# A change to a kernel

A Trainium2 kernel in Tile for eight cores. Each change is traced through the code before it is run; then its result is given, and at the end why.

## The inputs

From the reference program:

~~~python
kernel_name = 'mk_vit_tower_d1_tok_img256_e98e00'
~~~

The reference program's inputs, by name, type and shape, before any split over the cores:

~~~text
x: bfloat16 [4, 64, 512, 64]
L0_tok_W: bfloat16 [256, 1152]
L0_attn_Wq: bfloat16 [256, 256]
L0_attn_bq: bfloat16 [256]
L0_attn_Wk: bfloat16 [256, 256]
L0_attn_bk: bfloat16 [256]
L0_attn_Wv: bfloat16 [256, 256]
L0_attn_bv: bfloat16 [256]
L0_attn_decay: bfloat16 [256]
L0_attn_ln1_g: bfloat16 [256]
L0_attn_ln1_b: bfloat16 [256]
L0_attn_W1: bfloat16 [1024, 256]
L0_attn_b1: bfloat16 [1024]
L0_attn_W2: bfloat16 [256, 1024]
L0_attn_b2: bfloat16 [256]
L0_attn_ln2_g: bfloat16 [256]
L0_attn_ln2_b: bfloat16 [256]
L0_ffn_router_w: bfloat16 [8, 256]
L0_ffn_w1: bfloat16 [8, 256, 256]
L0_ffn_b1: bfloat16 [8, 256]
L0_ffn_w2: bfloat16 [8, 256, 256]
L0_ffn_b2: bfloat16 [8, 256]
~~~

## The kernel

This version passes the check below. Parts that the changes do not touch are left out, as marked.

~~~python
import ml_dtypes
import numpy as np
import concourse.bass as bass
from concourse import mybir
BF = mybir.dt.bfloat16
F32 = mybir.dt.float32
ACTF = mybir.ActivationFunctionType
ALU = mybir.AluOpType
ENG = mybir.EngineType
GROUPS = [list(range(8))]
EPS = 1e-5
NCH = 4
EVEN = [("r", 0), ("r", 2), ("r", 4), ("r", 6), ("r", 8), ("i", 2), ("i", 4), ("i", 6)]
ODD = [("r", 1), ("r", 3), ("r", 5), ("r", 7), ("i", 1), ("i", 3), ("i", 5), ("i", 7)]
def input_shard_spec():
    return {"x": (("core_a", "core_b"), None, None, "hbm")}
def _table():
    items = EVEN + ODD
    co = np.zeros((2, 64, 8, 4, 2), np.float32)
    for ch in range(8):
        for a in range(2):
            kind, f = items[2 * ch + a]
            for r in range(4):
                for h in range(2):
                    th = 2 * np.pi * f * (h * 4 + r) / 16
                    co[a, :, ch, r, h] = (np.cos(th) if kind == "r" else -np.sin(th)) / 4
    return np.concatenate([np.eye(128, dtype=np.float32), co.reshape(128, 64)], 1).astype(ml_dtypes.bfloat16)
class Sched:
    LAT = 150.0
    def __init__(self, tags):
        self.ops, self.last_w, self.readers, self.users, self.tag_of = [], {}, {}, {}, {}
        self.tags = tags
        self.bonus = 0.0
    def add(self, eng, dur, emit, r=(), w=(), alloc=None, post=0.0):
        k = len(self.ops)
        alloc = [] if alloc is None else [alloc] if not isinstance(alloc, list) else alloc
        for key, tag in alloc:
            self.tag_of[key] = tag
            w = list(w) + [key]
        preds = set()
        for key in r:
            preds.update(self.last_w.get(key, ()))
            if key in self.tag_of:
                self.users.setdefault(key, []).append(k)
            self.readers.setdefault(key, []).append(k)
        for key in w:
            preds.update(self.last_w.get(key, ()))
            preds.update(self.readers.get(key, ()))
            if key in self.tag_of:
                self.users.setdefault(key, []).append(k)
            self.last_w[key] = [k]
            self.readers[key] = []
        preds.discard(k)
        self.ops.append(dict(eng=eng, dur=dur, emit=emit, preds=preds, alloc=alloc, post=post, bonus=self.bonus, w=list(w)))
    def run(self, t0=0.0, free0=None, win=120.0):
        ops = self.ops
# ... lines 57 to 62 left out
        for k in range(n - 1, -1, -1):
            o = ops[k]
            prio[k] = o["dur"] + o["post"] + max((prio[s] + self.LAT for s in succ[k]), default=0.0)
        npred = [len(o["preds"]) for o in ops]
        ready = [t0] * n
        avail = {k for k in range(n) if npred[k] == 0}
        free = dict(free0 or {})
        slots = {t: [t0] * b for t, b in self.tags.items()}
        left = {key: len(set(u)) for key, u in self.users.items()}
# ... lines 72 to 77 left out
        while avail:
            best = {}
            starts = {}
            for k in avail:
# ... lines 82 to 88 left out
                best[e] = min(best.get(e, 1e18), s)
            assert starts, ("no slot can become free", [(ops[k]["eng"], ops[k]["alloc"]) for k in avail], {t: [k for k in left if self.tag_of[k] == t and 0 < left[k] < len(set(self.users[k]))] for t in slots if not slots[t]})
            eng = min(best, key=lambda e: best[e])
            cand = [k for k in starts if ops[k]["eng"] == eng and starts[k] <= best[eng] + win]
# ... lines 93 to 99 left out
            for key in uses[k]:
                left[key] -= 1
                rel[key] = max(rel[key], f + o["post"] + self.LAT)
                if left[key] == 0:
                    slots[self.tag_of[key]].append(rel[key])
            avail.discard(k)
            out.append((s, k))
            for x in succ[k]:
                lat = (60.0 if eng != "PE" else 0.0) if ops[x]["eng"] == eng else self.LAT
                ready[x] = max(ready[x], f + o["post"] + lat)
                npred[x] -= 1
                if npred[x] == 0:
                    avail.add(x)
        assert len(out) == n
        self.out = out
        out.sort(key=lambda a: (a[0], a[1]))
        for _, k in out:
            ops[k]["emit"]()
        return free
def kernel(tc, ins, outs):
    nc = tc.nc
    out = outs[0]
    x = ins["x"]
    pe, act, dve, pool, sp = nc.tensor, nc.scalar, nc.vector, nc.gpsimd, nc.sync
    import contextlib
    with contextlib.ExitStack() as es:
        const = es.enter_context(tc.sbuf_pool(name="const", bufs=1))
        small = es.enter_context(tc.sbuf_pool(name="small", bufs=4))
        PS = {"mm": 2, "tr": 2, "tk": 2, "mo": 2}
        psum_cm = contextlib.ExitStack()
        psp = {t: psum_cm.enter_context(tc.psum_pool(name="psa_" + t, bufs=b)) for t, b in PS.items()}
        early_cm = tc.sbuf_pool(name="early", bufs=1)
        early = early_cm.__enter__()
        def etile(shape, dt, name, **kw):
            return early.tile(shape, dt, name=name, **kw)
        def ctile(shape, dt, name):
            return const.tile(shape, dt, name=name)
        T = {}
        def ps(key, tag, shape, dt):
            T[key] = psp[tag].tile(shape, dt, name="p_" + tag, tag=tag)
            return T[key]
        tab = ctile([128, 192], BF, "tab")
        tab_d = nc.inline_tensor(_table(), name="own_tab")
        sp.dma_start(out=tab[:], in_=tab_d[:, :])
        ident = tab[:, 0:128]
        wtok = etile([128, 2, 1152], BF, "wtok")
        for a in range(2):
            (act, sp)[a].dma_start(out=wtok[:, a], in_=ins["L0_tok_W"][a * 128:(a + 1) * 128, :])
        xst = etile([128, 64, 4, 32], BF, "xst")
        xs = etile([128, 4, 4, 17, 32], BF, "xs")
        xv = x[0].rearrange("c (m h r) v -> h c m (r v)", h=2, r=4)
        vrow = etile([48, 128], BF, "vrow")
        vecs = [("decay", "L0_attn_decay", 2), ("g1", "L0_attn_ln1_g", 2), ("be1", "L0_attn_ln1_b", 2),
                ("bk", "L0_attn_bk", 2), ("bv", "L0_attn_bv", 2), ("bq", "L0_attn_bq", 2),
# ... lines 154 to 157 left out
        for nm, key, n in vecs:
            vcol[nm] = row
            src = ins[key]
            src = (src.rearrange("e f -> (e f)") if len(src.shape) == 2 else src).rearrange("(a p) -> a p", p=128)
            pool.dma_start(out=vrow[row:row + n, :], in_=src)
            row += n
        NV = row
        wnat = {}
        for q in range(4):
            for h in range(2):
                (sp if h == 0 else act).dma_start(
                    out=xst[h * 64:(h + 1) * 64, q * 16:(q + 1) * 16].rearrange("c m r v -> c m (r v)"),
                    in_=xv[h, :, q * 16:(q + 1) * 16])
            if q < 3:
                nm = ("Wk", "Wv", "Wq")[q]
                wnat[nm] = etile([128, 2, 256], BF, nm + "n")
                sp.dma_start(out=wnat[nm][:], in_=ins["L0_attn_" + nm].rearrange("(a p) k -> p a k", p=128))
        xe = ctile([128, 32], BF, "xe")
        for h in range(2):
            sp.dma_start(out=xe[h * 64:(h + 1) * 64], in_=x[0, :, 511, :])
        rwn = etile([8, 256], BF, "rwn")
        sp.dma_start(out=rwn[:], in_=ins["L0_ffn_router_w"][:, :])
        w1n = etile([128, 8, 256], BF, "w1n")
        sp.dma_start(out=w1n[:], in_=ins["L0_attn_W1"].rearrange("(a p) k -> p a k", p=128))
        w2n = etile([128, 2, 1024], BF, "w2n")
        sp.dma_start(out=w2n[:], in_=ins["L0_attn_W2"].rearrange("(a p) k -> p a k", p=128))
        b2row = ctile([1, 256], BF, "b2row")
        sp.dma_start(out=b2row[:], in_=ins["L0_attn_b2"].rearrange("(o k) -> o k", o=1))
        eb2 = ctile([8, 256], BF, "eb2")
        sp.dma_start(out=eb2[:], in_=ins["L0_ffn_b2"][:, :])
        ew1 = ctile([128, 8, 2, 256], BF, "ew1")
        ew2 = ctile([128, 8, 2, 256], BF, "ew2")
        sp.dma_start(out=ew1[:], in_=ins["L0_ffn_w1"].rearrange("e (a p) k -> p e a k", p=128))
        sp.dma_start(out=ew2[:], in_=ins["L0_ffn_w2"].rearrange("e (a p) k -> p e a k", p=128))
        hq = ctile([128, NCH, 4, 256], BF, "hq")
        rho = ctile([128, NCH, 4], F32, "rho")
        su1 = ctile([128, NCH, 4], F32, "su1")
        mu0 = ctile([128, NCH, 4], F32, "mu0")
        qd = ctile([128, 2, 2048], BF, "qd")
        rl = ctile([128, 2, 2048], BF, "rl")
        cprev = ctile([128, 2, 32], F32, "cprev")
        w1T = ctile([128, 16, 128], BF, "w1T")
        w2T = ctile([128, 16, 128], BF, "w2T")
        rwT = ctile([128, 2, 8], BF, "rwT")
        vec = ctile([128, 48], F32, "vec")
        ones = ctile([1, 128], BF, "ones")
        mhalf = ctile([128, 8], F32, "mhalf")
        ident_f = ctile([128, 128], F32, "ident_f")
        hT = etile([128, 2, 2048], BF, "hT")
        qP = etile([128, 2, 2048], BF, "qP")
        mem = etile([128, 2, NCH, 512], F32, "mem")
        wqkv = {nm: etile([128, 4, 128], BF, nm + "T") for nm in ("Wk", "Wv", "Wq")}
        dlo = etile([128, 2, 64], F32, "dlo")
        dhi = etile([128, 2, 33], F32, "dhi")
        dec = etile([128, 2, 512], F32, "dec")
        zrow = etile([128, 64], F32, "zrow")
        wp = etile([128, 2, 16, 64], BF, "wp")
        wT = etile([128, 8, 256], BF, "wT")
        kmat = etile([128, 64, 64], BF, "kmat")
        weff = etile([128, 4, 2, 256], BF, "weff")
        cl = etile([128, 2, 33], F32, "cl")
        csend = etile([2, 128], F32, "csend")
        cbuf = etile([2, 9, 128], F32, "cbuf")
        crecv = ctile([2, 8, 128], F32, "crecv")
        csel = etile([2, 128], F32, "csel")
        carry = etile([128, 2], F32, "carry")
        def V(nm, i):
            return vec[:, vcol[nm] + i:vcol[nm] + i + 1]
        def chunk_of(t, m, j):
            return t[:, m, j * 512:(j + 1) * 512]
        def seg(t, m, j):
            return chunk_of(t, m, j).rearrange("p (v nl i) -> p i nl v", nl=4, i=4)
        def n4(ap):
            return ap.rearrange("p (i nl v) -> p i nl v", i=4, nl=4)
        S = Sched(dict(PS, kT=3, kv=3, vT=3))
        X_AT = {0: 17600.0, 1: 21000.0, 2: 24400.0, 3: 27500.0}
        def arrive(key, t):
            S.add("dma_" + key, t, lambda: None, w=[key])
        arrive("tab", 2800.0)
        arrive("W", 4200.0)
        arrive("vrow", 14000.0)
        for q in range(4):
            arrive("x%d" % q, 7500.0 + 3400.0 * q)
        for i, nm in enumerate(("Wk", "Wv", "Wq")):
            arrive(nm, 9000.0 + 3400.0 * i)
        arrive("late", 20000.0)
        arrive("late2", 24000.0)
        def c_misc():
            dve.memset(ones[:], 1.0)
            dve.memset(mhalf[:], -0.5)
            dve.memset(zrow[:], 0.0)
            dve.memset(dhi[:, :, 0:1], 1.0)
            dve.memset(cl[:, :, 0:1], 0.0)
            dve.memset(cbuf[:, 0], 0.0)
        S.add("DVE", 500.0, c_misc, w=["misc"])
        S.add("DVE", 200.0, lambda: dve.tensor_copy(ident_f[:], ident), r=["tab"], w=["identf"])
        def mk_kmat(lo, hi, e):
            idx = tab[:, 0:64]
            e.tensor_tensor(out=kmat[:, lo:hi], in0=tab[:, 128 + lo:128 + hi].unsqueeze(2).to_broadcast([128, hi - lo, 64]),
                            in1=fold[:].unsqueeze(1).to_broadcast([128, hi - lo, 64]), op=ALU.mult)
        fold = etile([128, 64], BF, "fold")
        S.add("DVE", 100.0, lambda: dve.tensor_add(fold[:], tab[:, 0:64], tab[:, 64:128]), r=["tab"], w=["fold"])
        for g in range(4):
            eng, e, d = ("DVE", dve, 1150.0) if g in (0, 2) else ("Pool", pool, 1900.0)
            S.add(eng, d, lambda g=g, e=e: mk_kmat(g * 16, (g + 1) * 16, e), r=["tab", "fold"], w=["kmat%d" % g])
        wv = wtok[:].rearrange("p a (k c) -> p a k c", c=64)
        def mk_wp(par):
            for a in range(2):
                if par == 0:
                    dve.tensor_copy(wp[:, a, 0:5], wv[:, a, 0:9:2])
                    dve.tensor_copy(wp[:, a, 5:8], wv[:, a, 11:16:2])
                else:
                    act.copy(wp[:, a, 8:12], wv[:, a, 1:8:2])
                    act.copy(wp[:, a, 12:16], wv[:, a, 10:17:2])
        S.add("DVE", 700.0, lambda: mk_wp(0), r=["W"], w=["wp0"])
        S.add("ACT", 1700.0, lambda: mk_wp(1), r=["W"], w=["wp1"])
        def evac(eng, o, i):
            (act.copy if eng == "ACT" else dve.tensor_copy)(o, i)
        def tr4(name, dst, blocks, rkeys, wkey, eng):
            n = len(blocks)
            def f(name=name):
                pt = ps(name, "tr", [128, 4, 128], BF)
                for k, b in enumerate(blocks):
                    pe.transpose(pt[:, k], b, ident)
            S.add("PE", 70.0 * n, f, r=rkeys + ["tab"], alloc=(name, "tr"))
            S.add(eng, 478.0 if eng == "ACT" else 663.0, lambda: evac(eng, dst, T[name][:, 0:n].rearrange("p a b -> p (a b)")),
                  r=[name], w=[wkey])
        for c2 in range(4):
# ... lines 286 to 293 left out
        for rp in range(2):
            for par in range(2):
                def f(rp=rp, par=par):
                    p = ps(("we", rp, par), "mm", [128, 2, 256], F32)
                    for k in range(2):
                        for c in range(4):
                            ch = par * 4 + c
                            r = rp * 2 + k
                            pe.matmul(p[:, k], lhsT=kmat[:, (ch * 4 + r) * 2:(ch * 4 + r) * 2 + 2].rearrange("p h c -> p (h c)"),
                                      rhs=wT[:, ch], start=c == 0, stop=c == 3)
                S.add("PE", 1400.0, f, r=["wT%d" % (2 * par), "wT%d" % (2 * par + 1), "kmat%d" % (2 * par), "kmat%d" % (2 * par + 1)],
                      alloc=(("we", rp, par), "mm"))
            def g(rp=rp):
                sA[rp] = etile([128, 2, 256], F32, "sA%d" % rp)
                act.copy(sA[rp][:], T["we", rp, 0][:])
            S.add("ACT", 478.0, g, r=[("we", rp, 0)], w=["sA%d" % rp])
            for s in range(2):
                S.add("DVE", 663.0, lambda rp=rp, s=s: (dve.tensor_add if s == 0 else dve.tensor_sub)(
                    weff[:, rp * 2:rp * 2 + 2, s], sA[rp][:], T["we", rp, 1][:]),
                    r=["sA%d" % rp, ("we", rp, 1)], w=["weff%d%d" % (rp, s)])
        WEFF = ["weff%d%d" % (a, b) for a in range(2) for b in range(2)]
        def f():
            p = ps("vtr", "tr", [128, 48], BF)
            pe.transpose(p[:, 0:NV], vrow[0:NV, :], tab[0:NV, 0:NV])
        S.add("PE", 70.0, f, r=["vrow", "tab"], alloc=("vtr", "tr"))
        S.add("DVE", 120.0, lambda: dve.tensor_copy(vec[:, 0:NV], T["vtr"][:, 0:NV]), r=["vtr"], w=["vec"])
        def mk_dec():
            for m in range(2):
                dve.tensor_copy(dec[:, m], V("decay", m).to_broadcast([128, 512]))
                dve.memset(dec[:, m].rearrange("p (v n) -> p v n", n=16)[:, :, 0:1], 0.0)
        S.add("DVE", 1000.0, mk_dec, r=["vec"], w=["dec"])
        def mk_pow():
            for m in range(2):
                dve.tensor_tensor_scan(dlo[:, m], V("decay", m).to_broadcast([128, 64]), zrow[:], 1.0, op0=ALU.mult, op1=ALU.add)
            for m in range(2):
                dve.tensor_tensor_scan(dhi[:, m, 1:33], dlo[:, m, 63:64].to_broadcast([128, 32]), zrow[:, 0:32], 1.0,
                                       op0=ALU.mult, op1=ALU.add)
# ... lines 331 to 337 left out
                S.add(*(("DVE", 200.0) if j == 0 else ("Pool", 560.0)), lambda i=i, j=j: (dve if j == 0 else pool).tensor_copy(
                    xs[:, :, i, 4 * j:4 * j + 4], xst[:, 16 * j + i:16 * j + i + 13:4].rearrange("p m r v -> p r m v")),
                    r=["x%d" % j], w=[("xs", j, i)])
        S.add("DVE", 150.0, lambda: dve.tensor_copy(xs[:, :, 0, 16], xe[:].unsqueeze(1).to_broadcast([128, 4, 32])),
              r=["late"], w=[("xs", 4, 0)])
        for j in range(NCH):
            st = ("st", j)
            def mkst(j=j):
                for nm, w in (("st", 24), ("mv", 8), ("uv", 8), ("rr", 8), ("nmu", 4)):
                    T[nm, j] = small.tile([128, w], F32, name=nm, tag=nm)
# ... lines 348 to 350 left out
                def f(j=j, ip=ip, key=key):
                    p = ps(key, ("tk", "mo")[ip], [128, 2, 256], F32)
                    for k in range(2):
                        n_mm = 0
                        for s in range(2):
                            i = ip * 2 + k + s
                            lo = 4 * j + (1 if i == 4 else 0)
                            for r in range(4):
                                lhsT = xs[:, r, i % 4, lo:lo + 4].rearrange("p n v -> p (n v)")
                                pe.matmul(p[:, k], lhsT=lhsT, rhs=weff[:, r, s], start=n_mm == 0, stop=n_mm == 7)
                                n_mm += 1
                S.add("PE", 16 * 135.0, f, r=WEFF + need, alloc=(key, ("tk", "mo")[ip]))
                def f(j=j, ip=ip, key=key):
                    if ip == 0:
                        mkst(j)
                    for k in range(2):
                        i = ip * 2 + k
                        dve.bn_stats(T["st", j][:, i * 6:i * 6 + 6], T[key][:, k])
                    for k in range(2):
                        i = ip * 2 + k
                        dve.bn_aggr(T["mv", j][:, 2 * i:2 * i + 2], T["st", j][:, i * 6:i * 6 + 6])
                S.add("DVE", 960.0, f, r=[key], w=[("mv", j, ip)])
            def f(j=j):
                mv = T["mv", j][:].rearrange("p (i t) -> p i t", t=2)
                dve.tensor_scalar(T["uv", j][:, 0:4], mv[:, :, 1], 1.0 + EPS, EPS * EPS, op0=ALU.mult, op1=ALU.add)
                dve.tensor_scalar(T["uv", j][:, 4:8], mv[:, :, 1], EPS, None, op0=ALU.add)
            S.add("DVE", 142.0, f, r=[("mv", j, 0), ("mv", j, 1)], w=[("uv", j)])
            S.add("Pool", 1650.0, lambda j=j: pool.tensor_tensor(out=T["rr", j][:], in0=T["uv", j][:], in1=mhalf[:], op=ALU.pow),
                  r=[("uv", j), "misc"], w=[("rr", j)])
            S.add("DVE", 80.0, lambda j=j: dve.scalar_tensor_tensor(
                T["nmu", j][:], T["mv", j][:].rearrange("p (i t) -> p i t", t=2)[:, :, 0], -1.0, T["rr", j][:, 0:4],
                op0=ALU.mult, op1=ALU.mult), r=[("rr", j), ("mv", j, 0)], w=[("nmu", j)])
# ... lines 383 to 386 left out
            def f(j=j):
                dve.tensor_copy(mu0[:, j], T["mv", j][:].rearrange("p (i t) -> p i t", t=2)[:, :, 0])
                dve.tensor_mul(su1[:, j], T["uv", j][:, 0:4], T["rr", j][:, 0:4])
                dve.tensor_mul(rho[:, j], su1[:, j], T["rr", j][:, 4:8])
            S.add("DVE", 330.0, f, r=[("rr", j), ("mv", j, 0), ("nmu", j)], w=[("fx", j)])
            for m in range(2):
                key = ("ht", j, m)
                def f(j=j, m=m, key=key):
                    p = ps(key, "tr", [128, 4, 128], BF)
                    for i in range(4):
                        pe.transpose(p[:, i], hq[:, j, i, m * 128:(m + 1) * 128], ident)
                S.add("PE", 280.0, f, r=[("hq", j, i) for i in range(4)], alloc=(key, "tr"))
                S.add("ACT", 664.0, lambda j=j, m=m, key=key: act.activation(
                    seg(hT, m, j), T[key][:].rearrange("p i (nl v) -> p i nl v", nl=4), ACTF.Identity, bias=V("be1", m),
                    scale=V("g1", m)), r=[key, "vec"], w=[("hT", j, m)])
            def proj(nm, m, j, key, extra=()):
                def f():
                    p = ps(key, "mm", [128, 512], F32)
                    for k in range(2):
                        pe.matmul(p[:], lhsT=wqkv[nm][:, k * 2 + m], rhs=(seg if nm == "Wq" else chunk_of)(hT, k, j),
                                  start=k == 0, stop=k == 1)
                S.add("PE", 535.0, f, r=[nm + "T", ("hT", j, 0), ("hT", j, 1)], alloc=[(key, "mm")] + list(extra))
            for m in range(2):
                kk, kp, vp, kvk = ("kT", j, m), ("kp", j, m), ("vp", j, m), ("kv", j, m)
                proj("Wk", m, j, kp, [(kk, "kT"), (kvk, "kv")])
                def f(kk=kk, kp=kp, m=m):
                    T[kk] = early.tile([128, 512], BF, name="kT", tag="kT", bufs=3)
                    act.activation(T[kk][:], T[kp][:], ACTF.Identity, bias=V("bk", m))
                S.add("ACT", 571.0, f, r=[kp, "vec"], w=[kk])
                proj("Wv", m, j, vp)
                def f(kk=kk, vp=vp, kvk=kvk, m=m):
                    T[kvk] = early.tile([128, 512], BF, name="kv", tag="kv", bufs=3)
                    dve.scalar_tensor_tensor(T[kvk][:], T[vp][:], V("bv", m), T[kk][:], op0=ALU.add, op1=ALU.mult)
                vk = ("vT", j, m)
                def fa(vk=vk, vp=vp, m=m):
                    T[vk] = early.tile([128, 512], BF, name="vT", tag="vT", bufs=3)
                    act.activation(T[vk][:], T[vp][:], ACTF.Identity, bias=V("bv", m))
                def fb(kk=kk, vk=vk, kvk=kvk):
                    T[kvk] = early.tile([128, 512], BF, name="kv", tag="kv", bufs=3)
                    pool.tensor_tensor(out=T[kvk][:], in0=T[vk][:], in1=T[kk][:], op=ALU.mult)
                if j == NCH - 1:
                    S.add("DVE", 663.0, f, r=[vp, kk], w=[kvk])
                else:
                    S.add("ACT", 571.0, fa, r=[vp, "vec"], alloc=(vk, "vT"))
                    S.add("Pool", 1000.0, fb, r=[vk, kk], w=[kvk])
                if j > 0:
                    def f(kvk=kvk, m=m, j=j):
                        first = T[kvk][:].rearrange("p (v n) -> p v n", n=16)[:, :, 0]
                        prev = mem[:, m, j - 1].rearrange("p (v n) -> p v n", n=16)[:, :, 15]
                        dve.scalar_tensor_tensor(first, prev, V("decay", m), first, op0=ALU.mult, op1=ALU.add)
                    S.add("DVE", 100.0, f, r=[("mem", j - 1, m), "vec"], w=[kvk])
                S.add("DVE", 1116.0, lambda kvk=kvk, m=m, j=j: dve.tensor_tensor_scan(
                    mem[:, m, j], dec[:, m], T[kvk][:], 0.0, op0=ALU.mult, op1=ALU.add),
                    r=["dec", kvk], w=[("mem", j, m)])
            for m in range(2):
                qk = ("qp", j, m)
                proj("Wq", m, j, qk)
                S.add("ACT", 571.0, lambda j=j, m=m, qk=qk: act.activation(
                    chunk_of(qP, m, j), T[qk][:], ACTF.Identity, bias=V("bq", m)), r=[qk, "vec"], w=[("q", j, m)])
                S.add("Pool", 1930.0, lambda j=j, m=m: pool.tensor_tensor(
                    out=n4(chunk_of(qd, m, j)), in0=n4(chunk_of(qP, m, j)),
                    in1=dlo[:, m, 16 * j:16 * j + 16].rearrange("p (nl i) -> p i nl", i=4).unsqueeze(3).to_broadcast([128, 4, 4, 32]),
                    op=ALU.mult), r=[("q", j, m), "dpow"], w=[("qd", j, m)])
                S.add("DVE", 602.0, lambda j=j, m=m: dve.tensor_tensor(
                    out=n4(chunk_of(rl, m, j)), in0=mem[:, m, j].rearrange("p (v nl i) -> p i nl v", nl=4, i=4),
                    in1=n4(chunk_of(qP, m, j)), op=ALU.mult), r=[("q", j, m), ("mem", j, m)], w=[("rl", j, m)])
        for m in range(2):
            S.add("DVE", 110.0, lambda m=m: dve.tensor_tensor_scan(
                cl[:, m, 1:33], dlo[:, m, 63:64].to_broadcast([128, 32]),
                mem[:, m, 3].rearrange("p (v n) -> p v n", n=16)[:, :, 15], 0.0, op0=ALU.mult, op1=ALU.add),
                r=[("mem", 3, m), "dpow", "misc"], w=[("cl", m)])
        def f():
            T["cend"] = small.tile([128, 2], F32, name="cend")
            dve.tensor_copy(T["cend"][:], cl[:, :, 32])
        S.add("DVE", 70.0, f, r=[("cl", 0), ("cl", 1)], w=["cend"])
        def f():
            p = ps("pc", "tr", [2, 128], F32)
            pe.transpose(p[:], T["cend"][:], ident_f[:])
        S.add("PE", 70.0, f, r=["cend", "identf"], alloc=("pc", "tr"))
        S.add("DVE", 100.0, lambda: dve.tensor_copy(csend[:], T["pc"][:]), r=["pc"], w=["csend"])
        def f():
            with tc.collective(replica_groups=GROUPS, shared_outs=[crecv[:]], sems=1) as cc:
                inc = cc.remote_dma_broadcast_einops(crecv[:], csend[:], remote_sem=cc.sems[0], repeat="R p f -> S p R f")
                cc.wait_inc(cc.sems[0], inc, acquire=[crecv[:]])
        S.add("COLL", 100.0, f, r=["csend"], w=["crecv"], post=6500.0)
        def f():
            dve.tensor_copy(cbuf[:, 1:9], crecv[:])
            pid = nc.vector.partition_id()
            odd = nc.vector.snap(pid % 2)
            slot = nc.vector.snap(pid * odd, min_val=0, max_val=7)
            dve.tensor_copy(csel[:], cbuf[:, bass.ds(slot, 1), :].rearrange("p o f -> p (o f)"))
        S.add("DVE", 900.0, f, r=["crecv", "misc"], w=["csel"])
        def f():
            p = ps("pc2", "tr", [128, 2], F32)
            pe.transpose(p[:], csel[:], ident_f[0:2, 0:2])
        S.add("PE", 70.0, f, r=["csel", "identf"], alloc=("pc2", "tr"))
        def f():
            dve.tensor_copy(carry[:], T["pc2"][:])
            for m in range(2):
                dve.scalar_tensor_tensor(cprev[:, m], dhi[:, m, 0:32], carry[:, m:m + 1], cl[:, m, 0:32], op0=ALU.mult, op1=ALU.add)
        S.add("DVE", 300.0, f, r=["pc2", ("cl", 0), ("cl", 1), "dpow"], w=["cprev"])
        def qdc(j, m, e):
            o = chunk_of(qd, m, j).rearrange("p (a v) -> p a v", v=32)
            e.tensor_tensor(out=o, in0=o, in1=cprev[:, m].unsqueeze(1).to_broadcast([128, 16, 32]), op=ALU.mult)
        for m in range(2):
            S.add("DVE", 602.0, lambda m=m: qdc(0, m, dve), r=["cprev"], w=[("qd", 0, m)])
        for b0 in range(0, 16, 4):
            bl = [w1n[:, m, k * 128:(k + 1) * 128] for k in range(2) for m in range(8)][b0:b0 + 4]
            tr4("w1tr%d" % b0, w1T[:, b0:b0 + 4].rearrange("p a b -> p (a b)"), bl, ["late"], "w1T%d" % b0, ("ACT", "DVE")[b0 // 4 % 2])
            bl = [w2n[:, m, k * 128:(k + 1) * 128] for k in range(8) for m in range(2)][b0:b0 + 4]
            tr4("w2tr%d" % b0, w2T[:, b0:b0 + 4].rearrange("p a b -> p (a b)"), bl, ["late2"], "w2T%d" % b0, ("DVE", "ACT")[b0 // 4 % 2])
        def f():
            p = ps("prw", "tr", [128, 2, 8], BF)
            for k in range(2):
                pe.transpose(p[:, k], rwn[:, k * 128:(k + 1) * 128], tab[0:8, 0:8])
        S.add("PE", 100.0, f, r=["late"], alloc=("prw", "tr"))
        S.add("DVE", 80.0, lambda: dve.tensor_copy(rwT[:], T["prw"][:]), r=["prw"], w=["rwT"])
        order = tc.manual_schedule(engines={ENG.PE, ENG.Activation, ENG.DVE, ENG.Pool})
        order.__enter__()
        free = S.run()
        early_cm.__exit__(None, None, None)
        psum_cm.close()
        PS = {"mm": 3, "tr": 1, "tk": 2, "mo": 2}
        for t, b in PS.items():
            psp[t] = es.enter_context(tc.psum_pool(name="psb_" + t, bufs=b))
        LT = dict(xt=2, xx=2, h2=2, h2T=2, g1T=2, h1=2, mt=2, acc=2, mT=2, cwB=2, gT=3, ob=2)
        late = es.enter_context(tc.sbuf_pool(name="late", bufs=2, reuse_waits="tile"))
        dram = es.enter_context(tc.tile_pool(name="dram", bufs=2, space=bass.MemoryType.DRAM))
        S = Sched(dict(PS, every=1, **LT))
        def lt(key, shape, dt, bufs=None):
            T[key] = late.tile(shape, dt, name=key[0], tag=key[0], bufs=bufs or LT[key[0]])
            return T[key]
        def stats_op(key, mvk, src, rk, ip):
            def f():
                if ip == 0:
                    T[mvk] = small.tile([128, 4, 2], F32, name="bmv", tag="bmv")
                    T[mvk, "s"] = small.tile([128, 4, 6], F32, name="bst", tag="bst")
                for i in (2 * ip, 2 * ip + 1):
                    dve.bn_stats(T[mvk, "s"][:, i], src(i))
                for i in (2 * ip, 2 * ip + 1):
                    dve.bn_aggr(T[mvk][:, i], T[mvk, "s"][:, i])
            S.add("DVE", 850.0, f, r=rk, w=[(mvk, ip)])
        def rstd_ops(mvk, rkey):
            def f():
                T[rkey, "v"] = small.tile([128, 4], F32, name="bve", tag="bve")
                dve.tensor_scalar(T[rkey, "v"][:], T[mvk][:, :, 1], EPS, None, op0=ALU.add)
            S.add("DVE", 71.0, f, r=[(mvk, 0), (mvk, 1)], w=[(rkey, "v")])
            def f():
                T[rkey] = small.tile([128, 4], F32, name="brs", tag="brs")
                pool.tensor_tensor(out=T[rkey][:], in0=T[rkey, "v"][:], in1=mhalf[:, 0:4], op=ALU.pow)
            S.add("Pool", 983.0, f, r=[(rkey, "v")], w=[rkey])
        for j in range(NCH):
            K = lambda nm, j=j: (nm, j)
            S.bonus = -5000.0 * j
            if j > 0:
                for m in range(2):
                    S.add("Pool", 1930.0, lambda j=j, m=m: qdc(j, m, pool), w=[("qd", j, m)])
            def f(j=j):
                t = lt(("xx", j), [128, 4, 256], F32)
                for i in range(4):
                    pool.tensor_scalar(t[:, i], hq[:, j, i], su1[:, j, i:i + 1], mu0[:, j, i:i + 1], op0=ALU.mult, op1=ALU.add)
            S.add("Pool", 2110.0, f, alloc=(K("xx"), "xx"))
            for ip in range(2):
                key = ("px", j, ip)
                def f(j=j, ip=ip, key=key):
                    p = ps(key, "tk", [128, 2, 256], F32)
                    for k in range(2):
                        lo = j * 512 + (ip * 2 + k) * 128
                        for m in range(2):
                            o = p[:, k, m * 128:(m + 1) * 128]
                            pe.matmul(o, lhsT=rl[:, m, lo:lo + 128], rhs=ident, start=True, stop=False)
                            pe.matmul(o, lhsT=qd[:, m, lo:lo + 128], rhs=ident, start=False, stop=True)
                S.add("PE", 560.0, f, r=[("qd", j, 0), ("qd", j, 1), ("opx", j)][:2 + ip], w=[("opx", j)] if ip == 0 else [],
                      alloc=[(key, "tk")] + ([(K("xt"), "xt")] if ip == 0 else []))
                def f(j=j, ip=ip, key=key):
                    if ip == 0:
                        lt(("xt", j), [128, 4, 256], BF)
                    for k in range(2):
                        i = ip * 2 + k
                        dve.scalar_tensor_tensor(T["xt", j][:, i], hq[:, j, i], rho[:, j, i:i + 1], T[key][:, k],
                                                 op0=ALU.mult, op1=ALU.add)
                if ip == 0:
                    S.add("DVE", 800.0, f, r=[key], w=[("xt", j, 0), K("xt")])
# ... lines 570 to 573 left out
            def f(j=j):
                pool.tensor_tensor(out=T["xx", j][:], in0=T["xx", j][:], in1=T["xt", j][:], op=ALU.add)
            S.add("Pool", 2071.0, f, r=[K("xt"), ("xt", j, 0), ("xt", j, 1)], w=[K("xx")])
            def f(j=j):
                h2 = lt(("h2", j), [128, 4, 256], BF)
                mv = T["mv2", j]
                for i in range(4):
                    dve.tensor_scalar(h2[:, i], T["xt", j][:, i], mv[:, i, 0:1], T["r2", j][:, i:i + 1],
                                      op0=ALU.subtract, op1=ALU.mult)
            S.add("DVE", 660.0, f, r=[("r2", j), K("xt"), (("mv2", j), 0), (("mv2", j), 1)], alloc=(K("h2"), "h2"))
            def feat(srck, dstk, j=j, g=None):
                for m in range(2):
                    key = (dstk, "p", j, m)
                    def f(m=m, key=key):
                        p = ps(key, "tr", [128, 4, 128], BF)
                        for i in range(4):
                            pe.transpose(p[:, i], T[srck, j][:, i, m * 128:(m + 1) * 128], ident)
                    S.add("PE", 280.0, f, r=[(srck, j), ("of", dstk, j)][:1 + m], w=[("of", dstk, j)] if m == 0 else [], alloc=[(key, "tr")] + ([((dstk, j), dstk)] if m == 0 else []))
                    def f(m=m, key=key):
                        if m == 0:
                            lt((dstk, j), [128, 2, 512], BF)
                        pv = T[key][:].rearrange("p a b -> p (a b)")
                        if g is None:
                            act.copy(T[dstk, j][:, m], pv)
                        else:
                            act.activation(T[dstk, j][:, m], pv, ACTF.Identity, bias=V(g[1], m), scale=V(g[0], m))
# ... lines 600 to 607 left out
                def f(j=j, fb=fb, key=key):
                    p = ps(key, "mm", [128, 512], F32)
                    for k in range(2):
                        pe.matmul(p[:], lhsT=w1T[:, k * 8 + fb], rhs=T["h2T", j][:, k], start=k == 0, stop=k == 1)
                S.add("PE", 535.0, f, r=H2 + ([("om1", j)] if fb else []), w=[] if fb else [("om1", j)], alloc=[(key, "mm")] + ([(K("g1T"), "g1T")] if fb == 0 else []))
                def f(j=j, fb=fb, key=key):
                    if fb == 0:
                        lt(("g1T", j), [128, 8, 512], BF)
                    act.activation(T["g1T", j][:, fb], T[key][:], ACTF.Relu, bias=V("b1", fb))
# ... lines 617 to 623 left out
                    def f(j=j, ip=ip, k2=k2, key=key):
                        if k2 == 0:
                            ps(key, "tk", [128, 2, 256], F32)
                        p = T[key]
                        i = ip * 2 + k2
                        for k in range(8):
                            pe.matmul(p[:, k2], lhsT=T["g1T", j][:, k, i * 128:(i + 1) * 128],
                                      rhs=w2T[:, 2 * k:2 * k + 2].rearrange("p a b -> p (a b)"), start=k == 0, stop=False)
                        pe.matmul(p[:, k2], lhsT=ones[:], rhs=b2row[:], start=False, stop=True)
# ... lines 633 to 637 left out
                def f(j=j, ip=ip, key=key):
                    if ip == 0:
                        lt(("h1", j), [128, 4, 256], F32)
                    dve.tensor_add(T["h1", j][:, ip * 2:ip * 2 + 2], T[key][:], T["xx", j][:, ip * 2:ip * 2 + 2])
# ... lines 642 to 647 left out
            def f(j=j):
                mt = lt(("mt", j), [128, 4, 256], BF)
                mv = T["mv3", j]
                for i in range(4):
                    dve.tensor_scalar(mt[:, i], T["h1", j][:, i], mv[:, i, 0:1], T["r3", j][:, i:i + 1],
                                      op0=ALU.subtract, op1=ALU.mult)
            S.add("DVE", 800.0, f, r=[("r3", j), K("h1"), ("h1", j, 0), ("h1", j, 1), (("mv3", j), 0), (("mv3", j), 1)],
                  alloc=(K("mt"), "mt"))
            def f(j=j):
                a = lt(("acc", j), [128, 4, 256], F32)
                pool.tensor_tensor(out=a[:], in0=T["h1", j][:], in1=T["mt", j][:], op=ALU.add)
            S.add("Pool", 2071.0, f, r=[K("mt"), K("h1")], alloc=(K("acc"), "acc"))
            feat("mt", "mT")
            MT = [K("mT"), ("mT", j, 0), ("mT", j, 1)]
            def f(j=j):
                p = ps(("pl", j), "tr", [128, 4, 8], F32)
                for i in range(4):
                    for k in range(2):
                        pe.matmul(p[:, i], lhsT=T["mT", j][:, k, i * 128:(i + 1) * 128], rhs=rwT[:, k], start=k == 0, stop=k == 1)
            S.add("PE", 520.0, f, r=MT, alloc=(("pl", j), "tr"))
            def f(j=j):
                for nm in ("lg", "top", "ex", "th", "cw"):
                    T[nm] = small.tile([128, 4, 8], F32, name=nm, tag=nm)
                T["rt", j] = {nm: T[nm] for nm in ("lg", "top", "ex", "th", "cw")}
                R = T["rt", j]
                dve.tensor_copy(R["lg"][:], T["pl", j][:])
                for i in range(4):
                    dve.max(R["top"][:, i], R["lg"][:, i])
                dve.tensor_tensor(out=R["ex"][:], in0=R["lg"][:], in1=R["top"][:, :, 0:1].to_broadcast([128, 4, 8]), op=ALU.subtract)
# ... lines 677 to 679 left out
            def f(j=j):
                R = T["rt", j]
                lg, top, ex, th, cw = (R[k] for k in ("lg", "top", "ex", "th", "cw"))
                dve.tensor_tensor(out=cw[:], in0=lg[:], in1=top[:, :, 1:2].to_broadcast([128, 4, 8]), op=ALU.is_ge)
            S.add("DVE", 102.0, f, r=[("ex", j)], w=[("cw0", j)])
            def f(j=j):
                R = T["rt", j]
                lg, top, ex, th, cw = (R[k] for k in ("lg", "top", "ex", "th", "cw"))
                dve.tensor_scalar(ex[:], th[:], 1.0, None, op0=ALU.add)
                dve.reciprocal(ex[:], ex[:])
                dve.tensor_scalar(th[:], th[:], -1.0, 1.0, op0=ALU.mult, op1=ALU.add)
                dve.tensor_mul(ex[:], ex[:], th[:])
                S1 = small.tile([128, 4], F32, name="S", tag="S")
                S2 = small.tile([128, 4], F32, name="S2", tag="S2")
                dve.reduce_sum(S1[:], ex[:], axis=mybir.AxisListType.X)
                dve.tensor_mul(cw[:], cw[:], ex[:])
                dve.reduce_sum(S2[:], cw[:], axis=mybir.AxisListType.X)
                dve.scalar_tensor_tensor(S2[:], S1[:], 1e-12, S2[:], op0=ALU.mult, op1=ALU.max)
                dve.reciprocal(S2[:], S2[:])
                R["cwb"] = small.tile([128, 4, 8], BF, name="cwb", tag="cwb")
                dve.tensor_tensor(out=R["cwb"][:], in0=cw[:], in1=S2[:].unsqueeze(2).to_broadcast([128, 4, 8]), op=ALU.mult)
            S.add("DVE", 1700.0, f, r=[("th", j), ("cw0", j)], w=[("cwb", j)])
            def f(j=j):
                p = ps(("pcT", j), "tr", [8, 4, 128], BF)
                for i in range(4):
                    pe.transpose(p[:, i], T["rt", j]["cwb"][:, i], ident)
            S.add("PE", 280.0, f, r=[("cwb", j)], alloc=(("pcT", j), "tr"))
            def f(j=j):
                T["cT", j] = small.tile([8, 512], BF, name="cT", tag="cT")
                act.copy(T["cT", j][:], T["pcT", j][:].rearrange("p a b -> p (a b)"))
            S.add("ACT", 478.0, f, r=[("pcT", j)], w=[("cT", j)])
            def f(j=j):
                d = dram.tile([8, 512], BF, name="cTd", tag="cTd")
                sp.dma_start(out=d[:], in_=T["cT", j][:])
                b = lt(("cwB", j), [128, 8, 512], BF)
                sp.dma_start(out=b[:].rearrange("p e t -> p (e t)"),
                             in_=d[:].rearrange("e t -> (e t)").unsqueeze(0).to_broadcast([128, 4096]))
            S.add("SP", 200.0, f, r=[("cT", j)], alloc=(K("cwB"), "cwB"), post=7500.0)
            for ip in range(2):
                def f(j=j, ip=ip):
                    p = ps(("mo", j, ip), "mo", [128, 2, 256], F32)
                    for k2 in range(2):
                        i = ip * 2 + k2
                        pe.matmul(p[:, k2], lhsT=T["cT", j][:, i * 128:(i + 1) * 128], rhs=eb2[:], start=k2 == 0, stop=False)
                S.add("PE", 270.0, f, r=[("cT", j)] + ([("omo", j)] if ip else []), w=["omoc"] + ([] if ip else [("omo", j)]), alloc=(("mo", j, ip), "mo"))
            for e in range(8):
                for fb in range(2):
                    key = ("e1", j, e, fb)
                    def f(j=j, e=e, fb=fb, key=key):
                        p = ps(key, "mm", [128, 512], F32)
                        for k in range(2):
                            pe.matmul(p[:], lhsT=ew1[:, e, k, fb * 128:(fb + 1) * 128], rhs=T["mT", j][:, k], start=k == 0, stop=k == 1)
                    gk = ("gT", j, e)
                    S.add("PE", 535.0, f, r=MT + ([("oe", j, e)] if fb else []), w=[] if fb else [("oe", j, e), "oec"], alloc=[(key, "mm")] + ([(gk, "gT")] if fb == 0 else []))
                    def f(j=j, e=e, fb=fb, key=key, gk=gk):
                        if fb == 0:
                            lt(gk, [128, 2, 512], BF)
                        act.activation(T[gk][:, fb], T[key][:], ACTF.Gelu, bias=V("eb1", e * 2 + fb))
# ... lines 738 to 741 left out
                    S.add("DVE", 335.0, lambda j=j, e=e, fb=fb, gk=gk: dve.tensor_mul(
                        T[gk][:, fb], T[gk][:, fb], T["cwB", j][:, e]), r=[K("cwB"), gk], w=[(gk, fb)])
                for ip in range(2):
                    def f(j=j, e=e, ip=ip, gk=gk):
                        p = T["mo", j, ip]
                        for k2 in range(2):
                            i = ip * 2 + k2
                            for k in range(2):
                                pe.matmul(p[:, k2], lhsT=T[gk][:, k, i * 128:(i + 1) * 128], rhs=ew2[:, e, k],
                                          start=False, stop=e == 7 and k == 1 and k2 == 1)
                    S.add("PE", 540.0, f, r=[gk, (gk, 0), (gk, 1)], w=[("mo", j, ip)])
            for ip in range(2):
                def f(j=j, ip=ip):
                    if ip == 0:
                        lt(("ob", j), [128, 4, 256], BF)
                    dve.tensor_add(T["ob", j][:, 2 * ip:2 * ip + 2], T["mo", j, ip][:], T["acc", j][:, 2 * ip:2 * ip + 2])
                if ip == 0:
                    S.add("DVE", 663.0, f, r=[("mo", j, 0), K("acc")], w=[("ob", j, 0)], alloc=(K("ob"), "ob"))
                else:
                    S.add("DVE", 663.0, f, r=[("mo", j, 1), K("acc"), ("ob", j, 0)], w=[("ob", j, 1)])
            def f(j=j):
                every = late.tile([128, 8, 4 * 256], BF, name="every", tag="every", bufs=1)
                with tc.collective(replica_groups=GROUPS, shared_outs=[every[:]], sems=1) as cc:
                    inc = cc.remote_dma_broadcast_einops(every[:], T["ob", j][:].rearrange("p a b -> p (a b)"),
                                                         remote_sem=cc.sems[0], repeat="R p f -> S p R f")
                    cc.wait_inc(cc.sems[0], inc, acquire=[every[:]])
                for b in range(4):
                    for hf in range(2):
                        ov = out[b].rearrange("(hf v c nl i) d -> hf c nl v (i d)", hf=2, v=32, c=NCH, nl=4)[hf, j]
                        sp.dma_start(out=ov, in_=every[:, 2 * b + hf])
            S.add("COLL", 100.0, f, r=[K("ob"), ("ob", j, 0), ("ob", j, 1)], alloc=(("every", j), "every"), post=14000.0)
        S.run(t0=min(free["DVE"], free["PE"]), free0=free)
        order.__exit__(None, None, None)
~~~

## The check

Each version is built for the chip and then run in the instruction-level simulator with its race detector on. The run must end, and the outputs must be finite and agree with the reference within bounds. A version can fail by a data race, a semaphore race, a deadlock, NaN or inf, wrong values, a read of memory that it has not written, or a refusal by the build. The simulator fills memory that was never written with NaN and refuses most reads of bytes that still belong to an earlier tile. Tile gives a tile its slot at its first write; tiles of one tag take their slots in the order in which the code first writes them, while other ready work may be reordered; a deadlock over slots is found when the kernel is built.

## Change 1, to the kernel above

~~~diff
--- before.py
+++ after.py
@@ -2,6 +2,8 @@
 import numpy as np
 import concourse.bass as bass
 from concourse import mybir
+from concourse.libnrt import PhysicalAddress
+from concourse.replica_groups import get_dma_mask_from_physical, logical_to_physical_core_id
 BF = mybir.dt.bfloat16
 F32 = mybir.dt.float32
 ACTF = mybir.ActivationFunctionType
@@ -25,6 +27,15 @@
                     th = 2 * np.pi * f * (h * 4 + r) / 16
                     co[a, :, ch, r, h] = (np.cos(th) if kind == "r" else -np.sin(th)) / 4
     return np.concatenate([np.eye(128, dtype=np.float32), co.reshape(128, 64)], 1).astype(ml_dtypes.bfloat16)
+def _route(arm, src, dst):
+    base = arm.logical - arm.logical % 8
+    node = arm.pa.node_id
+    a = logical_to_physical_core_id(base + src, node)
+    b = logical_to_physical_core_id(base + dst, node)
+    pa = PhysicalAddress.from_phys(b)
+    return dict(pid=pa.pnc, routing_id=pa.rid, dma_engine_mask=get_dma_mask_from_physical(a, b))
+def _incs(arm, src, dst):
+    return bin(_route(arm, src, dst)["dma_engine_mask"]).count("1")
 class Sched:
     LAT = 150.0
     def __init__(self, tags):
@@ -128,6 +139,8 @@
         PS = {"mm": 2, "tr": 2, "tk": 2, "mo": 2}
         psum_cm = contextlib.ExitStack()
         psp = {t: psum_cm.enter_context(tc.psum_pool(name="psa_" + t, bufs=b)) for t, b in PS.items()}
+        dram = es.enter_context(tc.tile_pool(name="dram", bufs=2, space=bass.MemoryType.DRAM))
+        every = [dram.tile([7, 128, 1024], BF, name="every%d" % j, bufs=1) for j in range(NCH)]
         early_cm = tc.sbuf_pool(name="early", bufs=1)
         early = early_cm.__enter__()
         def etile(shape, dt, name, **kw):
@@ -202,7 +215,6 @@
         vec = ctile([128, 48], F32, "vec")
         ones = ctile([1, 128], BF, "ones")
         mhalf = ctile([128, 8], F32, "mhalf")
-        ident_f = ctile([128, 128], F32, "ident_f")
         hT = etile([128, 2, 2048], BF, "hT")
         qP = etile([128, 2, 2048], BF, "qP")
         mem = etile([128, 2, NCH, 512], F32, "mem")
@@ -216,11 +228,8 @@
         kmat = etile([128, 64, 64], BF, "kmat")
         weff = etile([128, 4, 2, 256], BF, "weff")
         cl = etile([128, 2, 33], F32, "cl")
-        csend = etile([2, 128], F32, "csend")
-        cbuf = etile([2, 9, 128], F32, "cbuf")
-        crecv = ctile([2, 8, 128], F32, "crecv")
-        csel = etile([2, 128], F32, "csel")
-        carry = etile([128, 2], F32, "carry")
+        csend = ctile([128, 2], F32, "csend")
+        crecv = ctile([128, 2], F32, "crecv")
         def V(nm, i):
             return vec[:, vcol[nm] + i:vcol[nm] + i + 1]
         def chunk_of(t, m, j):
@@ -248,9 +257,7 @@
             dve.memset(zrow[:], 0.0)
             dve.memset(dhi[:, :, 0:1], 1.0)
             dve.memset(cl[:, :, 0:1], 0.0)
-            dve.memset(cbuf[:, 0], 0.0)
         S.add("DVE", 500.0, c_misc, w=["misc"])
-        S.add("DVE", 200.0, lambda: dve.tensor_copy(ident_f[:], ident), r=["tab"], w=["identf"])
         def mk_kmat(lo, hi, e):
             idx = tab[:, 0:64]
             e.tensor_tensor(out=kmat[:, lo:hi], in0=tab[:, 128 + lo:128 + hi].unsqueeze(2).to_broadcast([128, hi - lo, 64]),
@@ -455,36 +462,20 @@
                 cl[:, m, 1:33], dlo[:, m, 63:64].to_broadcast([128, 32]),
                 mem[:, m, 3].rearrange("p (v n) -> p v n", n=16)[:, :, 15], 0.0, op0=ALU.mult, op1=ALU.add),
                 r=[("mem", 3, m), "dpow", "misc"], w=[("cl", m)])
+        S.add("DVE", 70.0, lambda: dve.tensor_copy(csend[:], cl[:, :, 32]), r=[("cl", 0), ("cl", 1)], w=["csend"])
         def f():
-            T["cend"] = small.tile([128, 2], F32, name="cend")
-            dve.tensor_copy(T["cend"][:], cl[:, :, 32])
-        S.add("DVE", 70.0, f, r=[("cl", 0), ("cl", 1)], w=["cend"])
+            for arm in tc.SwitchCoreId([ENG.Pool], n=256):
+                r = arm.logical % 8
+                if r % 2 == 0:
+                    oc.remote_dma(crecv[:], csend[:], remote_sem=oc.sems[NCH], **_route(arm, r, r + 1))
+                else:
+                    oc.wait_entry_barrier(synchronizes=[])
+                    oc.wait_inc(oc.sems[NCH], _incs(arm, r - 1, r), acquire=[crecv[:]])
+        S.add("COLL", 100.0, f, r=["csend", "misc"], w=["crecv"], post=4000.0)
         def f():
-            p = ps("pc", "tr", [2, 128], F32)
-            pe.transpose(p[:], T["cend"][:], ident_f[:])
-        S.add("PE", 70.0, f, r=["cend", "identf"], alloc=("pc", "tr"))
-        S.add("DVE", 100.0, lambda: dve.tensor_copy(csend[:], T["pc"][:]), r=["pc"], w=["csend"])
-        def f():
-            with tc.collective(replica_groups=GROUPS, shared_outs=[crecv[:]], sems=1) as cc:
-                inc = cc.remote_dma_broadcast_einops(crecv[:], csend[:], remote_sem=cc.sems[0], repeat="R p f -> S p R f")
-                cc.wait_inc(cc.sems[0], inc, acquire=[crecv[:]])
-        S.add("COLL", 100.0, f, r=["csend"], w=["crecv"], post=6500.0)
-        def f():
-            dve.tensor_copy(cbuf[:, 1:9], crecv[:])
-            pid = nc.vector.partition_id()
-            odd = nc.vector.snap(pid % 2)
-            slot = nc.vector.snap(pid * odd, min_val=0, max_val=7)
-            dve.tensor_copy(csel[:], cbuf[:, bass.ds(slot, 1), :].rearrange("p o f -> p (o f)"))
-        S.add("DVE", 900.0, f, r=["crecv", "misc"], w=["csel"])
-        def f():
-            p = ps("pc2", "tr", [128, 2], F32)
-            pe.transpose(p[:], csel[:], ident_f[0:2, 0:2])
-        S.add("PE", 70.0, f, r=["csel", "identf"], alloc=("pc2", "tr"))
-        def f():
-            dve.tensor_copy(carry[:], T["pc2"][:])
             for m in range(2):
-                dve.scalar_tensor_tensor(cprev[:, m], dhi[:, m, 0:32], carry[:, m:m + 1], cl[:, m, 0:32], op0=ALU.mult, op1=ALU.add)
-        S.add("DVE", 300.0, f, r=["pc2", ("cl", 0), ("cl", 1), "dpow"], w=["cprev"])
+                dve.scalar_tensor_tensor(cprev[:, m], dhi[:, m, 0:32], crecv[:, m:m + 1], cl[:, m, 0:32], op0=ALU.mult, op1=ALU.add)
+        S.add("DVE", 200.0, f, r=["crecv", ("cl", 0), ("cl", 1), "dpow"], w=["cprev"])
         def qdc(j, m, e):
             o = chunk_of(qd, m, j).rearrange("p (a v) -> p a v", v=32)
             e.tensor_tensor(out=o, in0=o, in1=cprev[:, m].unsqueeze(1).to_broadcast([128, 16, 32]), op=ALU.mult)
@@ -501,6 +492,8 @@
                 pe.transpose(p[:, k], rwn[:, k * 128:(k + 1) * 128], tab[0:8, 0:8])
         S.add("PE", 100.0, f, r=["late"], alloc=("prw", "tr"))
         S.add("DVE", 80.0, lambda: dve.tensor_copy(rwT[:], T["prw"][:]), r=["prw"], w=["rwT"])
+        dve.memset(crecv[:], 0.0)
+        oc = es.enter_context(tc.collective(replica_groups=GROUPS, shared_outs=[crecv[:]] + [e[:] for e in every], sems=NCH + 1))
         order = tc.manual_schedule(engines={ENG.PE, ENG.Activation, ENG.DVE, ENG.Pool})
         order.__enter__()
         free = S.run()
@@ -511,8 +504,7 @@
             psp[t] = es.enter_context(tc.psum_pool(name="psb_" + t, bufs=b))
         LT = dict(xt=2, xx=2, h2=2, h2T=2, g1T=2, h1=2, mt=2, acc=2, mT=2, cwB=2, gT=3, ob=2)
         late = es.enter_context(tc.sbuf_pool(name="late", bufs=2, reuse_waits="tile"))
-        dram = es.enter_context(tc.tile_pool(name="dram", bufs=2, space=bass.MemoryType.DRAM))
-        S = Sched(dict(PS, every=1, **LT))
+        S = Sched(dict(PS, **LT))
         def lt(key, shape, dt, bufs=None):
             T[key] = late.tile(shape, dt, name=key[0], tag=key[0], bufs=bufs or LT[key[0]])
             return T[key]
@@ -760,15 +752,18 @@
                 else:
                     S.add("DVE", 663.0, f, r=[("mo", j, 1), K("acc"), ("ob", j, 0)], w=[("ob", j, 1)])
             def f(j=j):
-                every = late.tile([128, 8, 4 * 256], BF, name="every", tag="every", bufs=1)
-                with tc.collective(replica_groups=GROUPS, shared_outs=[every[:]], sems=1) as cc:
-                    inc = cc.remote_dma_broadcast_einops(every[:], T["ob", j][:].rearrange("p a b -> p (a b)"),
-                                                         remote_sem=cc.sems[0], repeat="R p f -> S p R f")
-                    cc.wait_inc(cc.sems[0], inc, acquire=[every[:]])
-                for b in range(4):
-                    for hf in range(2):
-                        ov = out[b].rearrange("(hf v c nl i) d -> hf c nl v (i d)", hf=2, v=32, c=NCH, nl=4)[hf, j]
-                        sp.dma_start(out=ov, in_=every[:, 2 * b + hf])
-            S.add("COLL", 100.0, f, r=[K("ob"), ("ob", j, 0), ("ob", j, 1)], alloc=(("every", j), "every"), post=14000.0)
+                ob = T["ob", j][:].rearrange("p a b -> p (a b)")
+                for arm in tc.SwitchCoreId([ENG.Pool], n=256):
+                    r = arm.logical % 8
+                    if r:
+                        oc.remote_dma(every[j][r - 1], ob, remote_sem=oc.sems[j], **_route(arm, r, 0))
+                    else:
+                        oc.wait_entry_barrier(synchronizes=[])
+                        oc.wait_inc(oc.sems[j], sum(_incs(arm, q, 0) for q in range(1, 8)), acquire=[every[j][:]])
+                for r in range(8):
+                    ov = out[r // 2].rearrange("(hf v c nl i) d -> hf c nl v (i d)", hf=2, v=32, c=NCH, nl=4)[r % 2, j]
+                    src = every[j][r - 1].rearrange("(nl v) f -> nl v f", nl=4) if r else ob
+                    sp.dma_start(out=ov, in_=src)
+            S.add("COLL", 100.0, f, r=[K("ob"), ("ob", j, 0), ("ob", j, 1)], post=8000.0)
         S.run(t0=min(free["DVE"], free["PE"]), free0=free)
         order.__exit__(None, None, None)
~~~

### Trace

1. The hunks in order.
   - The imports add `PhysicalAddress`, `get_dma_mask_from_physical` and `logical_to_physical_core_id`.
   - `_route` and `_incs` give a destination, an engine mask and that mask's popcount.
   - `dram` moves up. Four DRAM tiles `every0..3`, shape [7,128,1024] BF, one slot each, are created.
   - `ident_f`, `cbuf`, `csel`, `carry` and the `cbuf` memset go. `csend` and `crecv` become const [128,2] F32.
   - The carry exchange becomes a point-to-point send inside `SwitchCoreId`, on `oc.sems[4]`. Two PE transposes (tag `tr`) go.
   - `crecv` is zeroed and one collective `oc` with 5 semaphores is opened before the manual schedule.
   - The late `dram` pool and the slot tag `every` go from the second schedule.
   - The output gather becomes sends to core 0 on `oc.sems[j]`, then eight output DMAs per chunk.

2. Names. `oc` is used in closures defined earlier in the text, but they run in `S.run()`, after `oc = es.enter_context(...)`. `dram` is still bound when the `cTd` closure runs. `every` is now a list, and the old local `every` is gone with its hunk. Does anything printed still read `ident_f`, `identf`, `cbuf` or `carry`? The transposes that used `ident_f` are removed; the other transposes use `ident` or slices of `tab`. Nothing printed is left dangling.

3. Carry values. Before, core `pid` picked `cbuf[:, slot]` with `slot = pid * odd`. Row 0 is zero and row s holds core s-1, so core 3 read core 2 and core 4 read zeros. Now r=0 sends to 1, r=2 to 3, r=4 to 5 and r=6 to 7. Even cores keep `dve.memset(crecv[:], 0.0)`. Column m of `crecv` is `cl[:, m, 32]` of the even neighbour, and `crecv[:, m:m + 1]` takes the place of `carry[:, m:m + 1]`. The two transposes only undid each other, so the numbers agree.

4. Operand legality. `dve.tensor_copy(csend[:], cl[:, :, 32])` is F32 [128,2] in SBUF. `crecv[:, m:m + 1]` is a [P,1] scalar beside F32 tensors, which the Trainium skill allows. All start at partition 0, so quadrants match. No PSUM or DMA mix arises.

5. Can the carry land before the zeroing, or a reader run before the carry? The memset precedes `tc.collective(... shared_outs=[crecv[:]] ...)`, whose entry barrier is what a sender must respect. Odd cores run `oc.wait_inc(oc.sems[NCH], _incs(arm, r - 1, r), acquire=[crecv[:]])`. The DVE read lists `r=["crecv", ...]` and follows in emission; the acquire makes it depend on the wait. Whether `remote_dma` itself waits for the entry barrier in every arm is not printed, so no fault can rest on that.

6. Semaphore counts. Core 1 waits for `_incs(arm, 0, 1)`, the popcount of the very mask core 0 passes. For chunk 0, core 0 waits on `sems[0]` for the sum over q=1..7, all senders' full counts, so no subset can satisfy it. Chunk 2 uses `sems[2]` and chunk 3 `sems[3]`; the carry uses `sems[4]`. One semaphore serves one wait, which also meets the Trainium skill's warning that transfers sharing a semaphore must be counted to the full total. On cores 1..7 `sems[0..3]` are neither incremented nor waited upon. No ambiguous wait appears.

7. Deadlock. Core 0's Pool stops at the carry only to send. Core 1's Pool waits for core 0, which waits for nobody there beyond the barrier. Later core 0's Pool waits for chunk j of cores 1..7; beyond the barrier, only core 1 of those cores depends on core 0, through the earlier carry. For j=0, 1 and 3 the dependency runs toward core 0 and never back. The removed waits were the per-chunk collectives' barriers; each chunk now has a buffer of its own, so no reuse needs them. `csend` is const and is not overwritten.

8. Buffers. `ob` has two slots; its readers are now the remote send and the local output DMA, both traced by Tile, so the slot for j=2 waits on chunk 0's readers. In SBUF the 16 KiB per partition tile `every` is gone, while a few bytes are added to const. DRAM gains 4 × 7 × 128 × 1024 × 2 = 7,340,032 bytes. Neither is a limit.

9. Output indices. On core 0 for r=1: `every[0][0]` viewed `(nl v) f` goes to `out[0]`, half 1, chunk 0. For r=5: `every[j][4]` goes to `out[2]`, half 1. For r=7: `every[3][6]` goes to `out[3]`, half 1. r=0 is `ob` itself to `out[0]`, half 0. Partition order nl, v is that of the former `every[:, 2 * b + hf]`. Core 0's output is complete and right.

10. Now the other cores. Who writes `every[j]` on core 3? The only writer is `oc.remote_dma(every[j][r - 1], ob, remote_sem=oc.sems[j], **_route(arm, r, 0))`, whose destination is always core 0. Before, `repeat="R p f -> S p R f"` filled `every` on every core. No memset touches the DRAM tiles.

11. Who reads `every[j]` on core 3? The loop `for r in range(8):` stands outside the switch, with no guard. For r=1 it takes `every[j][0]`, and `sp.dma_start(out=ov, in_=src)` reads 128×1024 elements; likewise up to r=7, for j=0 through 3. These bytes were never written on cores 1..7, so they hold the NaN fill, and these DMAs would copy them into `out` there. In addition `out[0]` half 0 on core 3 receives core 3's own `ob`, not core 0's.

12. Does any line make those outputs irrelevant? `input_shard_spec` only places `x`; no printed line says that core 0's output alone is read. The passing code produced the whole result on all eight cores. If only core 0 is compared and a DMA may copy unwritten DRAM, the change is harmless; otherwise it is fatal on seven cores.

13. Weighing. Carry, counts, ordering and core 0's gather trace through. The one fault in the printed lines is certain on every schedule: cores 1..7 read `every0..3` unwritten. It is met at the first output DMA of chunk 0, as an unwritten read before it can appear as NaN in an output. The doubt is whether those cores and DRAM reads are examined at all. The forecast is a failure by the read of unwritten memory, with a substantial chance of a pass.

Verdict before the run: it reads memory that it has not written, or goes out of bounds (chance of passing: 45 in 100).

### Result

The version produced NaN or inf.

~~~text
concourse.bass_interp.WorkerFailure: Worker process crashed during simulation: 2 (exit code 1), 3 (exit code 1), 4 (exit code 1), 5 (exit code 1), 6 (exit code 1), 7 (exit code 1), 8 (exit code 1)
Worker 2 raised bass_rust.NonfiniteError: every0_114 has 131072 nan elements, 100%
(The other workers' errors are in this exception's `raised`, and on stderr.)
~~~

## Trying a fix

Step 11 found this fault: every0_114 is every[0] on workers 2 to 8, which are cores 1 to 7, and 131072 elements are one 128 x 1024 slice, wholly unwritten. The eight output reads belong only in the arm that received the data.

~~~diff
--- before.py
+++ after.py
@@ -761,8 +761,8 @@
                         oc.wait_entry_barrier(synchronizes=[])
                         oc.wait_inc(oc.sems[j], sum(_incs(arm, q, 0) for q in range(1, 8)), acquire=[every[j][:]])
-                for r in range(8):
-                    ov = out[r // 2].rearrange("(hf v c nl i) d -> hf c nl v (i d)", hf=2, v=32, c=NCH, nl=4)[r % 2, j]
-                    src = every[j][r - 1].rearrange("(nl v) f -> nl v f", nl=4) if r else ob
-                    sp.dma_start(out=ov, in_=src)
+                        for q in range(8):
+                            ov = out[q // 2].rearrange("(hf v c nl i) d -> hf c nl v (i d)", hf=2, v=32, c=NCH, nl=4)[q % 2, j]
+                            src = every[j][q - 1].rearrange("(nl v) f -> nl v f", nl=4) if q else ob
+                            pool.dma_start(out=ov, in_=src)
             S.add("COLL", 100.0, f, r=[K("ob"), ("ob", j, 0), ("ob", j, 1)], post=8000.0)
         S.run(t0=min(free["DVE"], free["PE"]), free0=free)
~~~

Only core 0 now reads every0 to every3, after its full count, so no core copies unwritten bytes. The Pool queue issues these reads because the switch covers Pool alone; its wait cannot close a cycle, since beyond the entry barrier only core 1 needs core 0, for the earlier carry. The main risk is that out stays unwritten on cores 1 to 7, should their outputs be compared too. Chance of passing: 52 in 100.

The patched version passed the check.

The pass confirms the cause: core 0 alone now issues the output DMAs, and `out` left unwritten on cores 1 to 7 is accepted. This cures the fault; the patched version was not run on a chip. "every[0] on workers 2 to 8" goes beyond the message, which prints that error for worker 2 only. The patch also moves core 0's wait for each chunk from the SP queue to the Pool queue, ahead of later Pool work.

## Why change 1 failed

The rule that decides the case comes from the check's statement: never-written memory holds NaN, and here a DMA that reads it is reported.

Before the change, `repeat="R p f -> S p R f"` filled `every` on each core, so the unguarded reads were safe.

The announced count does not replace that. It stands in core 0's arm; the join pads the other arms, which supplies a count but no data.

On a chip only the checker objects: cores 1 to 7 would copy stale DRAM into outputs that the passing version does not fill either (not run).

The trace in hindsight. The forecast of a failure and its cause were right, though the result is classed as NaN or inf, not as an unwritten read. Steps 10 and 11 decided it.

Step 6 is false in "neither incremented nor waited upon": the join pads the other arms to core 0's total, and reads after it wait for that.
Step 7 is false in "Core 1's Pool waits for core 0" and "core 0's Pool waits for chunk j": `wait_inc` holds no engine by default; later accesses to the acquired buffers wait.
Step 8 is false in "a few bytes are added to const": the old `crecv` (4096 bytes per partition) and `ident_f` (512) leave it, and the new `csend` and `crecv` take 8 bytes each, so it shrinks.
Step 13 is one DMA early in "the first output DMA of chunk 0": for r=0 the source is `ob`, and r=1 is the first that reads `every[0]`.

Step 12's doubt is settled in both halves. A DMA's read of unwritten DRAM is examined on cores other than core 0 too. The patched version writes `out` on core 0 only and passes, so the check does not need the other cores' outputs; step 11's second point, a core's own `ob` in `out[0]`, would therefore not fail the check by itself, and it is gone with those DMAs.

To carry over. When a broadcast to all cores becomes sends to one core, check that no other core still reads its own copy of the receive buffer unless something has written it there; here that meant moving the reads into the receiving core's arm. A padded semaphore count after the join does not mean that the other cores' buffers were written.
